# Cross-attention block followed by top-4 mixture-of-experts with a shared expert

A Trainium2 kernel in raw Bass, and a series of changes to it. Each change is traced through the code, then its result is given.

A software pipeline over 64 batch rows runs normalisation, cross-attention and routing on all engines, and the Pool queue scatters each token's four copies into `x_rows`, grouped by expert. Then 36 groups of 8 tiles of 128 rows pass through the experts: SP loads `xin`, PE runs `gate_up`, `down`, `turn_x` and `turn_h`, ACT runs `silu`, `evac` and `h_turned`, DVE runs `hidden`, `take_dest` and `result`, and Pool scatters `y_sb` into `y_rows`. The PSUM banks, `xT`, `sg`, `h` and `hT` alternate between two slots, while `xin`, `y_sb` and `didx` have eight. Last, a shared expert is computed in 16 chunks and combined on DVE with the gated rows of `y_rows`. There is no automatic synchronisation: every order between engines comes from explicit semaphore counts, four semaphores per tile stage or eight for the DMAs.

## The inputs

The reference program's inputs, by name, type and shape:

~~~text
x: float32 [64, 128, 128]
ctx_768: float32 [64, 77, 96]
g_xattn: float32 [1]
g_ffn: float32 [1]
L0_xattn_Wq: float32 [128, 128]
L0_xattn_bq: float32 [128]
L0_xattn_Wk: float32 [96, 128]
L0_xattn_bk: float32 [128]
L0_xattn_Wv: float32 [96, 128]
L0_xattn_bv: float32 [128]
L0_xattn_Wo: float32 [128, 128]
L0_xattn_bo: float32 [128]
L0_ffn_router_w: float32 [32, 128]
L0_ffn_router_bias: float32 [32]
L0_ffn_gate_w: float32 [32, 128, 128]
L0_ffn_up_w: float32 [32, 128, 128]
L0_ffn_down_w: float32 [32, 128, 128]
L0_ffn_sgate_w: float32 [512, 128]
L0_ffn_sup_w: float32 [512, 128]
L0_ffn_sdown_w: float32 [128, 512]
~~~

## The kernel

This version passes the check below. Parts that the changes do not touch are left out, as marked.

~~~python
from contextlib import ExitStack
import concourse.bass as bass
from concourse import mybir
F32 = mybir.dt.float32
BF16 = mybir.dt.bfloat16
U32 = mybir.dt.uint32
I32 = mybir.dt.int32
ALU = mybir.AluOpType
ACT = mybir.ActivationFunctionType
AX_X = mybir.AxisListType.X
B, T, D = 64, 128, 128
NKV, CKV = 77, 96
NH = 16
HD = D // NH
CLAMP = 10000.0
EPS = 1e-5
E, H = 32, 128
TOPK = 4
HS = 512
NS = HS // 128
TOKENS = B * T
CHUNKS = B // 4
ROW = D + 1
STRIDE = TOKENS + 128
DUMMY = E * STRIDE
XROWS = DUMMY + 128
TILES = 288
U3 = 8
TG = TILES // U3
PADS_SP = 20
NOWHERE = 1 << 20
C_ID, C_TRI, C_ONE, C_IOTA, C_EOFF, C_T, C_DEST, C_STEP, C_PADD, C_P, C_MASK, C_IND, C_END = (
    0, 128, 256, 384, 416, 448, 458, 462, 466, 467, 468, 472, 484)
W_Q, W_O, W_R, W_SG, W_SU, W_SD, W_END = 0, 128, 256, 288, 800, 1312, 1824
V_RB, V_BO, V_BQ, V_GX, V_GF, V_END = 0, 32, 160, 161, 162, 163
GH = 4
NG = NH // GH
GK = GH * NKV
CH = -(-GK // 128)
LASTCH = GK - 128 * (CH - 1)
FILLS = NG * CH // 4
GC = GH * HD + GH
GS = 4 * GC
PROBS = NG * GK + 128 * CH - GK
def build(nc, x, ctxT, wk, wv, wts, vecs, consts, gu, dn, out):
    x_rows = nc.dram_tensor("x_rows", (XROWS, ROW), F32).ap()
    y_rows = nc.dram_tensor("y_rows", (TOKENS * TOPK, D), F32).ap()
    row_dram = nc.dram_tensor("row_dram", (TG, U3), I32).ap()
    exp_dram = nc.dram_tensor("exp_dram", (TG, U3 + 2), I32).ap()
    with ExitStack() as stack:
        def sb(name, shape, dt=F32):
            return stack.enter_context(nc.sbuf_tensor(name, shape, dt))
        def sem(name):
            return stack.enter_context(nc.semaphore(name))
        def sems(name, n=2):
            return [sem(f"{name}{i}") for i in range(n)]
        cst = sb("cst", [128, C_END])
        w = sb("w", [128, W_END])
# ... lines 59 to 99 left out
        lg = sb("lg", [128, E])
        top = sb("top", [128, 8])
        ntop = sb("ntop", [128, 1])
        idx = sb("idx", [128, 8], U32)
# ... lines 104 to 145 left out
        ps = stack.enter_context(nc.psum_tensor("ps", [128, 8, 512], F32))
# ... lines 147 to 157 left out
        S = {n: sem(n) for n in names.split()}
# ... lines 159 to 164 left out
        xin_in, y_sent = sems("xin_in", U3), sems("y_sent", U3)
        xT_p, xT_d, gu_p, sg_d, h_d, hT_p, hT_d, dn_p, y_d, didx_d = (sems(n, 4) for n in (
            "xT_p", "xT_d", "gu_p", "sg_d", "h_d", "hT_p", "hT_d", "dn_p", "y_d", "didx_d"))
        yld_in, out_sent = sems("yld_in"), sems("out_sent")
        sg_p, ssg_d, hs_d, sy_p, take_d, acc_d = (sem(n) for n in ("sg_p", "ssg_d", "hs_d", "sy_p", "take_d", "acc_d"))
        def need(eng, s, count):
            if not isinstance(count, int) or count > 0:
                eng.wait_ge(s, count)
        passed = sem("passed")
        def need_first(eng, s, count):
            need(eng, s, count)
            if not isinstance(count, int):
                eng.sem_inc(passed, 1)
        def pipeline(eng, step):
            for i in range(-2, 4):
                step(i, i % 2, lambda k, i=i: 0 <= i + k < B)
            with eng.Fori(1, B // 4 - 1) as j:
                for u in range(4):
                    step(4 * j + u, u % 2, lambda k: True)
            for i in range(B - 4, B + 3):
                step(i, i % 2, lambda k, i=i: 0 <= i + k < B)
        def upto(m, u, each, slots=2):
            return each * ((m - u) // slots) if isinstance(m, int) else each // slots * (m - u)
        def counts(eng, j, last=0, dma=False):
            per_body, each = (1, 16) if dma else (U3 // 4, 1)
            return [each * (per_body * j + k) if isinstance(j, int) else eng.snap(each * (per_body * j + k))
                    for k in range(last + 1)]
        def tile_done(eng, places, n, u):
            need(eng, places[u % len(places)], n[u // len(places) + 1])
        def numbers(eng, table, j, n, top):
            return nc.values_load_multi_w_load_instructions(
                table[0:1, bass.ds(j * n, n)], engines=[eng.engine], min_val=0, max_val=top,
                                  skip_runtime_bounds_check_because="the table is computed within its bounds")[1]
        block = stack.enter_context(nc.Block())
        @block.sync
        def _(sp):
            sp.dma_start(cst[:, :], consts).then_inc(s_cst, 16)
            sp.dma_start(vec[:, :], vecs).then_inc(s_vec, 16)
            xv = x.rearrange("b t d -> t b d")
            at = 0
            for q, n in enumerate((2, 14, 16, 32)):
                sp.dma_start(x_all[:, at * D:(at + n) * D].rearrange("p (b d) -> p b d", d=D),
                             xv[:, at:at + n, :]).then_inc(s_x[q], 16)
                at += n
                if q == 0:
                    sp.dma_start(wk_sb[:, :], wk).then_inc(s_wkv, 16)
                    sp.dma_start(wv_sb[:, :], wv).then_inc(s_wkv, 16)
                    for m in range(2):
                        sp.dma_start(ctx_sb[:, m, :], ctxT[:, m * NKV:(m + 1) * NKV]).then_inc(ctx_in[m], 16)
                    sp.dma_start(w[:, :], wts).then_inc(s_w, 16)
            def step(i, u, has):
                if has(2) and not (isinstance(i, int) and i < 0):
                    need(sp, kv_p, i + 1)
                    sp.dma_start(ctx_sb[:, u, :], ctxT[:, bass.ds((i + 2) * NKV, NKV)]).then_inc(ctx_in[u], 16)
            sp.dma_start(w_gu[:, :], gu).then_inc(s_moe, 16)
            sp.dma_start(w_dn[:, :], dn).then_inc(s_moe, 16)
            pipeline(sp, step)
            sp.wait_ge(s_pad, 3)
            sp.wait_ge(t_basei, 1)
            sp.dma_start(x_rows[DUMMY:DUMMY + 128, :], pad[:, :]).then_inc(t_padded, 16)
            with sp.Fori(0, PADS_SP) as e:
                first = sp.value_load(basei[0:1, bass.ds(e, 1)], min_val=0, max_val=XROWS - 128)
                sp.dma_start(x_rows[bass.ds(first, 128), :], pad[:, :]).then_inc(t_padded, 16)
            sp.wait_ge(t_tab, 2)
            sp.dma_start(row_dram, tab_r[0:TG, :]).then_inc(t_store, 16)
# ... lines 230 to 238 left out
            def load_tiles(j):
                firsts = numbers(sp, rows_sb, j, U3, XROWS - 128)
                n = counts(sp, j - 1, U3 // 4) if not isinstance(j, int) or j else [0] * U3
                for u in range(U3):
                    tile_done(sp, didx_d, n, u)
                    sp.dma_start(xin[:, u, :], x_rows[bass.ds(firsts[u], 128), :]).then_inc(xin_in[u], 16)
            load_tiles(0)
            with sp.Fori(1, TG) as j:
                load_tiles(j)
            for u in range(U3):
# ... lines 249 to 251 left out
            def load_y(c, v):
                need(sp, acc_d, 4 * TOPK * (c - 1))
                sp.dma_start(yld[:, v, :, :, :].rearrange("p q k d -> p q (k d)"),
                             yv[:, bass.ds(4 * c, 4), :]).then_inc(yld_in[v], 16)
            def store(c, v):
                need(sp, acc_d, 4 * TOPK * (c + 1))
                sp.dma_start(outv[:, bass.ds(4 * c, 4), :], acc[:, v, 0, :, :]).then_inc(out_sent[v], 16)
            for v in range(2):
                load_y(v, v)
            with sp.Fori(0, CHUNKS // 2 - 1) as j:
                for v in range(2):
                    store(2 * j + v, v)
                    load_y(2 * j + v + 2, v)
            for v in range(2):
                store(CHUNKS - 2 + v, v)
            for v in range(2):
                sp.wait_ge(out_sent[v], 16 * (CHUNKS // 2))
        @block.gpsimd
        def _(pool):
            pool.wait_ge(s_cst, 16)
            nc.gpsimd.tensor_copy(dest[:, 1, :], cst[:, C_DEST:C_DEST + TOPK]).then_inc(s_dest0, 1)
            nc.gpsimd.memset(pad[:, 0:D], 0.0).then_inc(s_pad, 1)
            pool.wait_ge(s_pad, 1)
            nc.gpsimd.tensor_copy(pad[:, D:ROW].bitcast(U32), cst[:, C_PADD:C_PADD + 1]).then_inc(s_pad, 2)
            pool.wait_ge(s_b2g, 1)
            pool.wait_ge(s_dest0, 1)
            def step(i, u, has):
                o = 1 - u
                if isinstance(i, int) and i in (-2, 0, 2):
                    for q in {-2: (0,), 0: (1,), 2: (2, 3)}[i]:
                        pool.wait_ge(s_x[q], 16)
                if has(0):
                    need_first(pool, xn_d, i + 1)
                    xi = x_all[:, bass.ds(i * D, D)]
                    nc.gpsimd.tensor_tensor(xi, xi, bias2[:, :], ALU.add).then_inc(xb_d, 1)
                if has(2):
                    m = i + 2
                    need(pool, rs1_d, m + 1)
                    need(pool, xnT_p, m - 1)
                    need_first(pool, xn_d, m)
                    nc.gpsimd.tensor_tensor(xc[:, :], x_all[:, bass.ds(m * D, D)],
                                            mv1[:, u, 0:1].broadcast_to([128, D]), ALU.subtract).then_inc(xc_d, 1)
                    need(pool, xc_d, m + 1)
                    nc.gpsimd.tensor_tensor(xn[:, u, :], xc[:, :], rs1[:, u:u + 1].broadcast_to([128, D]),
                                            ALU.mult).then_inc(xn_d, 1)
                if has(-3):
                    m, v = i - 3, o
                    need(pool, slot_d, m + 1)
                    need_first(pool, dest_d, m)
                    nc.gpsimd.tensor_copy(payload[:, v, :, D:ROW].rearrange("p k o -> p (k o)").bitcast(U32),
                                          dest[:, 1 - v, :]).then_inc(pidx_d, 1)
                    need(pool, pidx_d, m + 1)
                    nc.gpsimd.tensor_tensor(dest[:, v, :], dest[:, 1 - v, :], cst[:, C_STEP:C_STEP + TOPK],
                                            ALU.add).then_inc(dest_d, 1)
                    for k in range(TOPK):
                        nc.gpsimd.indirect_dma_start(
                            x_rows, bass.IndirectOffsetOnAxis(ap=slot[:, v, k:k + 1], axis=0),
                            payload[:, v, k, :], None).then_inc(sent[v], 16)
            pipeline(pool, step)
            pool.wait_ge(t_padidx, 1)
            pool.wait_ge(s_pad, 3)
            for e in range(PADS_SP, E):
                nc.gpsimd.indirect_dma_start(x_rows, bass.IndirectOffsetOnAxis(ap=padidx[:, e:e + 1], axis=0),
                                             pad[:, :], None).then_inc(t_padded2, 16)
            def scatter(n, u):
                need_first(pool, y_d[u % 4], n[u // 4 + 1])
                nc.gpsimd.indirect_dma_start(
                    y_rows, bass.IndirectOffsetOnAxis(ap=didx[:, u:u + 1], axis=0), y_sb[:, u, :], None,
                    bounds_check=TOKENS * TOPK - 1, oob_is_err=False).then_inc(y_sent[u], 16)
            with pool.Fori(0, TG) as j:
                n = counts(pool, j, U3 // 4)
                for u in range(U3):
                    scatter(n, u)
        @block.scalar
        def _(act):
            act.wait_ge(s_vec, 16)
            nc.scalar.activation(tg[:, :], vec[:, V_GX:V_GF + 1], ACT.Tanh).then_inc(s_tg, 1)
            nc.scalar.mul(bq_s[:, :], vec[:, V_BQ:V_BQ + 1], HD ** -0.5).then_inc(s_bq, 1)
            nc.scalar.preload_act_table_set("natural_log_exp_and_others")
            act.wait_ge(s_bq, 1)
            act.wait_ge(s_eps, 1)
            act.wait_ge(s_zero, 3)
            def step(i, u, has):
                o = 1 - u
                def fill(f):
                    need(act, pt_p, FILLS * (i - 1) + f + 1)
                    need(act, pv_p, FILLS * (i - 2) + f + 1)
                    nc.scalar.copy(pT[:, f, :, :].rearrange("p a b -> p (a b)"), ps_p[:, :]).then_inc(pt_d, 1)
                if has(2):
                    m = i + 2
                    need(act, mv1_d, m + 1)
                    need(act, xn_d, m - 1)
                    nc.scalar.activation(lv1[:, u:u + 1], mv1[:, u, 1:2], ACT.Ln, bias=eps[:, :]).then_inc(lv1_d, 1)
                    need(act, lv1_d, m + 1)
                    nc.scalar.activation(rs1[:, u:u + 1], lv1[:, u:u + 1], ACT.Exp, scale=-0.5).then_inc(rs1_d, 1)
                def relu(n):
                    p = prob[:, u, 2 * n * GK:2 * (n + 1) * GK]
                    need(act, diff_d, 2 * i + n + 1)
                    nc.scalar.activation(p, p, ACT.Relu, scale=-1.0).then_inc(relu_d, 1)
                def exp(n):
                    p = prob[:, u, 2 * n * GK:2 * (n + 1) * GK]
                    need(act, relu_d, 2 * i + n + 1)
                    nc.scalar.activation(p, p, ACT.Exp, scale=-1.0).then_inc(exp_d, 1)
# ... lines 355 to 364 left out
                if has(-3):
                    need(act, ntop_d, i - 2)
                    need(act, gate_d, i - 3)
                    nc.scalar.activation(e4[:, :], top[:, 0:TOPK], ACT.Exp, bias=ntop[:, :],
                                         accum_out=se4[:, :]).then_inc(e4_d, 1)
                if has(-1):
# ... lines 371 to 396 left out
                    nc.scalar.copy(vt[:, o, 0:CH - 1, :, 0:GH * HD],
                                   ps_f[:, 0:(CH - 1) * D].rearrange("p (c g d) -> p c g d", c=CH - 1, g=NG)
                                   ).then_inc(vt_d, 1)
                    nc.scalar.copy(vt[0:LASTCH, o, CH - 1, :, 0:GH * HD],
                                   ps_f[0:LASTCH, (CH - 1) * D:CH * D].rearrange("p (g d) -> p g d", g=NG)
                                   ).then_inc(vt_d, 1)
                if has(-2):
                    need(act, x2T_p, i - 1)
                    need(act, lg_p, i - 2)
                    nc.scalar.copy(x2T[:, :], ps_b[:, 0:T]).then_inc(x2T_d, 1)
                    nc.scalar.copy(x2T_all[:, bass.ds((i - 2) * T, T)], ps_b[:, 0:T]).then_inc(x2Ta_d, 1)
                if has(0):
                    exp(1)
            pipeline(act, step)
            nc.scalar.preload_act_table(ACT.Silu)
            def evac(n, u):
                tile_done(act, xT_p, n, u)
                nc.scalar.copy(xT[:, u % 2, :], bank[u % 2][:, 0:128]).then_inc(xT_d[u % 4], 1)
            def silu(n, u):
                tile_done(act, gu_p, n, u)
                nc.scalar.activation(sg[:, u % 2, :], bank[2 + u % 2][:, 0:H], ACT.Silu).then_inc(sg_d[u % 4], 1)
            def h_turned(n, u):
                tile_done(act, hT_p, n, u)
                nc.scalar.copy(hT[:, u % 2, :], bank[4 + u % 2][:, 0:128]).then_inc(hT_d[u % 4], 1)
            def body(j, first=False, last=False):
                n = counts(act, j, U3 // 4 + 1)
                for u in range(U3):
                    silu(n, u)
                    if not (last and u >= U3 - 2):
                        evac(n, u + 2)
                    if not (first and u == 0):
                        h_turned(n, u - 1)
            for u in range(2):
                evac(counts(act, 0, 1), u)
            body(0, first=True)
            with act.Fori(1, TG - 1) as j:
                body(j)
            body(TG - 1, last=True)
            h_turned(counts(act, TG - 1, U3 // 4), U3 - 1)
            def ssilu(n, u):
                need(act, sg_p, 2 * n + 1)
                need(act, hs_d, n - 1)
                nc.scalar.activation(ssg[:, u % 2, :], bank[u % 2][:, :], ACT.Silu).then_inc(ssg_d, 1)
            for n in range(4):
                ssilu(n, n)
            with act.Fori(1, B // 4) as j:
                for u in range(4):
                    ssilu(4 * j + u, u)
        @block.vector
        def _(dve):
            nc.vector.memset(prob[:, :, NG * GK:PROBS], 0.0).then_inc(s_zero, 1)
            nc.vector.memzero(vt[:, :, :, :, :]).then_inc(s_zero, 1)
            nc.vector.memzero(qT[:, :, :, :]).then_inc(s_zero, 1)
            nc.vector.memset(eps[:, :], EPS).then_inc(s_eps, 1)
            dve.wait_ge(s_cst, 16)
            nc.vector.tensor_copy(tri[:, :], cst[:, C_TRI:C_TRI + 128]).then_inc(s_tri, 1)
            nc.vector.tensor_copy(ones[:, :], cst[:, C_ONE:C_ONE + 128]).then_inc(s_tri, 1)
            nc.vector.tensor_copy(base[:, 0, :], cst[:, C_EOFF:C_EOFF + E]).then_inc(s_base0, 1)
            dve.wait_ge(s_zero, 3)
            for n in range(2):
# ... lines 457 to 465 left out
            def step(i, u, has):
                o = 1 - u
                if isinstance(i, int) and i in (-2, 0, 2):
                    for q in {-2: (0,), 0: (1,), 2: (2, 3)}[i]:
                        dve.wait_ge(s_x[q], 16)
# ... lines 471 to 477 left out
                if has(2):
                    m = i + 2
                    nc.vector.bn_stats(st1[:, u, :], x_all[:, bass.ds(m * D, D)]).then_inc(st1_d, 1)
                if has(-2):
                    need(dve, rden_d, i - 1)
# ... lines 483 to 488 left out
                if has(2):
                    need(dve, xn_d, i + 1)
                    need_first(dve, st1_d, i + 3)
                    nc.vector.bn_aggr(mv1[:, u, :], st1[:, u, :]).then_inc(mv1_d, 1)
                def maxima(n):
                    need(dve, s_p, 2 * i + n + 1)
                    nc.vector.reduce_max(mx[:, 2 * GH * n:2 * GH * (n + 1)].rearrange("p (g a) -> p g a", a=GH),
                                         ps[:, 2 * n:2 * n + 2, 0:GK].rearrange("p g (a k) -> p g a k", k=NKV),
                                         AX_X).then_inc(mx_d, 1)
# ... lines 498 to 507 left out
                if has(-3):
# ... lines 509 to 511 left out
                    need(dve, lg_d, m + 1)
                    need_first(dve, e4_d, m)
                    nc.vector.max(top[:, :], lg[:, :]).then_inc(top_d, 1)
                    need(dve, top_d, m + 1)
                    nc.vector.tensor_scalar(ntop[:, :], top[:, 0:1], -1.0, None, ALU.mult).then_inc(ntop_d, 1)
                    nc.vector.max_index(idx[:, :], top[:, :], lg[:, :]).then_inc(idx_d, 1)
                if has(0):
                    maxima(1)
# ... lines 520 to 529 left out
                if has(0):
                    need(dve, mx_d, 2 * i + 2)
                    nc.vector.tensor_scalar(mxc[:, :], mx[:, :], -CLAMP, CLAMP, ALU.max, ALU.min).then_inc(mxc_d, 1)
                xi = x_all[:, bass.ds((i - 2) * D, D)] if has(-2) else None
                def difference(n):
                    nc.vector.scalar_tensor_tensor(
                        out=prob[:, u, 2 * n * GK:2 * (n + 1) * GK].rearrange("p (g a k) -> p g a k", g=2, a=GH),
                        in0=ps[:, 2 * n:2 * n + 2, 0:GK].rearrange("p g (a k) -> p g a k", k=NKV), scalar=-CLAMP,
                        in1=mxc[:, 2 * GH * n:2 * GH * (n + 1)].rearrange("p (g a) -> p g a", a=GH).unsqueeze(
                            3).broadcast_to([128, 2, GH, NKV]),
                        op0=ALU.max, op1=ALU.subtract).then_inc(diff_d, 1)
# ... lines 541 to 549 left out
                if has(-2):
                    need_first(dve, x1_d, i - 1)
                    nc.vector.bn_stats(st2[:, :], xi).then_inc(st2_d, 1)
                if has(-3):
# ... lines 554 to 559 left out
                if has(-2):
                    need_first(dve, st2_d, i - 1)
                    nc.vector.bn_aggr(mv2[:, :], st2[:, :]).then_inc(mv2_d, 1)
                if has(0):
# ... lines 564 to 576 left out
                if has(-3):
# ... lines 578 to 584 left out
                    need(dve, rse_d, m + 1)
                    nc.vector.tensor_scalar(gates[:, bass.ds(m * TOPK, TOPK)], e4[:, :], rse4[:, :], tg[:, 1:2],
                                            ALU.mult, ALU.mult).then_inc(gate_d, 1)
            pipeline(dve, step)
            steps = [0]
            def link(ins):
                steps[0] += 1
                ins.then_inc(t_step, 1)
                dve.wait_ge(t_step, steps[0])
            last = base[:, B % 2, :]
            dve.wait_ge(base_d, B)
            nc.vector.tensor_copy(basei[:, :], base[0:1, B % 2, :]).then_inc(t_basei, 1)
            nc.vector.tensor_scalar(padidx[:, :], last, cst[:, C_P:C_P + 1], None, ALU.add).then_inc(t_padidx, 1)
            link(nc.vector.tensor_tensor(cnt[:, :], last, cst[:, C_EOFF:C_EOFF + E], ALU.subtract))
            link(nc.vector.tensor_scalar(cnti[:, :], cnt[:, :], 127.0, None, ALU.add))
            link(nc.vector.tensor_single_scalar(ntilei[:, :], cnti[:, :], 7, ALU.logical_shift_right))
# ... lines 601 to 608 left out
            link(nc.vector.tensor_tensor(past[:, :, :], tnum.unsqueeze(2).broadcast_to(wide),
                                         ends[:, :].unsqueeze(1).broadcast_to(wide), ALU.is_ge))
            link(nc.vector.reduce_sum(et[:, :], past[:, :, :], AX_X))
            nc.vector.tensor_scalar(tab_e[:, :], et[:, :], float(E - 1), None, ALU.min).then_inc(t_tab, 1)
            half = [128, U3, E]
            link(nc.vector.tensor_scalar(valid[:, :], et[:, 2:], float(E), None, ALU.is_lt))
            link(nc.vector.tensor_tensor(oht[:, :, :], iota.unsqueeze(1).broadcast_to(half),
                                         et[:, 2:].unsqueeze(2).broadcast_to(half), ALU.is_equal))
            link(nc.vector.tensor_tensor(past[:, 0:U3, :], oht[:, :, :],
                                         adj[:, :].unsqueeze(1).broadcast_to(half), ALU.mult))
            link(nc.vector.reduce_sum(srow[:, :], past[:, 0:U3, :], AX_X))
            link(nc.vector.tensor_scalar(trow[:, :], tnum[:, 2:], 128.0, float(-DUMMY), ALU.mult, ALU.add))
            link(nc.vector.tensor_tensor(row2[:, :], trow[:, :], valid[:, :], ALU.mult))
            link(nc.vector.tensor_tensor(trow[:, :], row2[:, :], srow[:, :], ALU.add))
            nc.vector.tensor_scalar(tab_r[:, :], trow[:, :], float(DUMMY), None, ALU.add).then_inc(t_tab, 1)
            def hidden(n, u):
                tile_done(dve, sg_d, n, u)
                nc.vector.tensor_tensor(h[:, u % 2, :], sg[:, u % 2, :], bank[2 + u % 2][:, H:2 * H],
                                        ALU.mult).then_inc(h_d[u % 4], 1)
            def take_dest(n16, u):
                tile_done(dve, y_sent, n16, u - U3)
                nc.vector.tensor_copy(didx[:, u:u + 1], xin[:, u, D:ROW].bitcast(U32)).then_inc(didx_d[u % 4], 1)
            def result(n, u):
                tile_done(dve, dn_p, n, u)
                nc.vector.tensor_copy(y_sb[:, u % U3, :], bank[6 + u % 2][:, 0:D]).then_inc(y_d[u % 4], 1)
            def body(j, first=False):
                n, n16 = counts(dve, j, U3 // 4), counts(dve, j, dma=True)
                for u in range(U3):
                    if not (first and u < 2):
                        result(n, u - 2)
                    hidden(n, u)
                    take_dest(n16, u)
            body(0, first=True)
            with dve.Fori(1, TG) as j:
                body(j)
            for u in range(2):
                result(counts(dve, TG), u - 2)
            def shared_hidden(n, u):
                need(dve, ssg_d, n + 1)
                need(dve, sg_p, 2 * n + 2)
                need(dve, sy_p, 4 * (n - 1))
                nc.vector.tensor_tensor(hs[:, u % 2, :], ssg[:, u % 2, :], bank[2 + u % 2][:, :],
                                        ALU.mult).then_inc(hs_d, 1)
            def take(c, v):
                need(dve, out_sent[v], 8 * (c - v) if isinstance(c, int) else dve.snap(8 * (c - v)))
                for q in range(4):
                    need(dve, sy_p, 16 * c + 12 + q + 1)
                    nc.vector.scalar_tensor_tensor(out=acc[:, v, 0, q, :], in0=bank[4 + q][:, 0:D],
                                                   scalar=tg[:, 1:2], in1=x_all[:, bass.ds((4 * c + q) * D, D)],
                                                   op0=ALU.mult, op1=ALU.add).then_inc(take_d, 1)
            def combine(c, v, k):
                if k == 0:
                    need(dve, yld_in[v], 8 * (c - v) + 16)
                    need(dve, take_d, 4 * c + 4)
                else:
                    need(dve, acc_d, 4 * (TOPK * c + k))
                for q in range(4):
                    nc.vector.scalar_tensor_tensor(out=acc[:, v, (k + 1) % 2, q, :], in0=yld[:, v, q, k, :],
                                                   scalar=gates[:, bass.ds((4 * c + q) * TOPK + k, 1)],
                                                   in1=acc[:, v, k % 2, q, :], op0=ALU.mult,
                                                   op1=ALU.add).then_inc(acc_d, 1)
            for n in range(4):
                shared_hidden(n, n)
            for v in range(2):
                dve.wait_ge(yld_in[v], 16)
            def chunk(c, v):
                for u in range(4):
                    shared_hidden(4 * c + u, u)
                    if u == 0:
                        take(c - 1, 1 - v)
                    combine(c - 1, 1 - v, u)
            chunk(1, 1)
            with dve.Fori(1, CHUNKS // 2) as j:
                for v in range(2):
                    chunk(2 * j + v, v)
            take(CHUNKS - 1, 1)
            for k in range(TOPK):
                combine(CHUNKS - 1, 1, k)
        @block.tensor
        def _(pe):
            pe.wait_ge(s_cst, 16)
            pe.wait_ge(s_w, 16)
            pe.wait_ge(s_wkv, 32)
            pe.wait_ge(s_vec, 16)
            pe.wait_ge(s_tri, 2)
            pe.wait_ge(s_zero, 4)
            def step(i, u, has):
                o = 1 - u
                def turn(f):
                    m = i - 1
                    need(pe, exp_d, 2 * m + (1 if f == 0 else 2))
                    need(pe, pt_d, FILLS * m + f)
                    for n in range(4):
                        g, c = divmod(4 * f + n, CH)
                        at = g * GK + 128 * c
                        r = nc.tensor.transpose(ps_p[:, n * T:(n + 1) * T], prob[:, o, at:at + 128], ident)
                    r.then_inc(pt_p, 1)
                def context(f):
                    m = i - 1
                    need(pe, pt_d, FILLS * m + f + 1)
                    if f == 0:
                        need(pe, vt_d, 2 * (m + 1))
                        need(pe, on_d, m)
                    for n in range(4):
                        g, c = divmod(4 * f + n, CH)
                        near = min(max(g - 1, 0), NG - 3)
                        at = g * GS - (g - near) * GC
                        r = nc.tensor.matmul(ps_o[:, at:at + 3 * GC], pT[:, f, n, :],
                                             vt[:, o, c, near:near + 3, :].rearrange("p g c -> p (g c)"),
                                             start=c == 0, stop=c == CH - 1)
                    r.then_inc(pv_p, 1)
                def keys_values():
                    if has(1):
                        m = i + 1
                        need(pe, ctx_in[o], upto(m, o, 16) + 16)
                        need(pe, vt_d, 2 * m)
                        for n, wkv in enumerate((wk_sb, wv_sb)):
                            r = nc.tensor.matmul(ps_f[:, n * NKV:(n + 1) * NKV], wkv[:, :], ctx_sb[:, o, :],
                                                 start=True, stop=True)
                        r.then_inc(kv_p, 1)
# ... lines 729 to 732 left out
                for g in range(NG):
                    if g == 2:
                        keys_values()
                    if g == 2 and has(-3):
                        need(pe, x2Ta_d, i - 2)
                        nc.tensor.matmul(ps_b[:, 0:E], x2T[:, :], w[:, W_R:W_R + E], start=True,
                                         stop=True).then_inc(lg_p, 1)
                    if g == 2 and has(-1):
                        turn(0)
                    if g == 2 and has(0):
                        need(pe, diff_d, 2 * i)
                    if has(0):
# ... lines 745 to 767 left out
                if has(-3):
                    m = i - 3
                    need(pe, oh_d, m + 1)
                    need(pe, x1_d, m + 2 if has(-2) else 0)
                    for n, lhs in enumerate((tri, ones)):
                        for k in range(TOPK):
# ... lines 774 to 788 left out
                if has(-1):
                    context(2)
                if has(-2):
                    need(pe, x2_d, i - 1)
                    need(pe, base_d, i - 2)
                    nc.tensor.transpose(ps_b[:, 0:T], payload[:, u, 0, 0:D], ident).then_inc(x2T_p, 1)
            pipeline(pe, step)
            pe.wait_ge(s_moe, 32)
            pe.wait_ge(t_load, 32)
            def turn_x(n16, u):
                tile_done(pe, xin_in, n16, u)
                nc.tensor.transpose(bank[u % 2][:, 0:128], xin[:, u % U3, 0:D], ident).then_inc(xT_p[u % 4], 1)
            def gate_up(n, u, e):
                tile_done(pe, xT_d, n, u)
                nc.tensor.matmul(bank[2 + u % 2][:, 0:2 * H], xT[:, u % 2, :], w_gu[:, bass.ds(e * (2 * H), 2 * H)],
                                 start=True, stop=True).then_inc(gu_p[u % 4], 1)
            def turn_h(n, u):
                tile_done(pe, h_d, n, u)
                nc.tensor.transpose(bank[4 + u % 2][:, 0:128], h[:, u % 2, :], ident).then_inc(hT_p[u % 4], 1)
            def down(n, u, e):
                tile_done(pe, hT_d, n, u)
                nc.tensor.matmul(bank[6 + u % 2][:, 0:D], hT[:, u % 2, :], w_dn[:, bass.ds(e * D, D)], start=True,
                                 stop=True).then_inc(dn_p[u % 4], 1)
            def tiles(j, first=False, last=False):
                es = numbers(pe, exps_sb, j, U3 + 2, E - 1)
                n, n16 = counts(pe, j, U3 // 4), counts(pe, j, 2, dma=True)
                for u in range(U3):
                    gate_up(n, u, es[u + 2])
                    if not (first and u < 2):
                        down(n, u - 2, es[u])
                    if not (last and u >= U3 - 2):
                        turn_x(n16, u + 2)
                    if not (first and u == 0):
                        turn_h(n, u - 1)
                return es
            for u in range(2):
                turn_x(counts(pe, 0, 1, dma=True), u)
            tiles(0, first=True)
            with pe.Fori(1, TG - 1) as j:
                tiles(j)
            es = tiles(TG - 1, last=True)
            n = counts(pe, TG - 1, U3 // 4)
            turn_h(n, U3 - 1)
            down(n, U3 - 2, es[U3])
            down(n, U3 - 1, es[U3 + 1])
            for u in range(4):
                pe.wait_ge(y_d[u], TILES // 4)
            pe.wait_ge(x2Ta_d, B)
            def shared_up(c, n, u):
                need(pe, ssg_d, n - 1)
                need(pe, hs_d, n - 1)
                for which, (at, bk) in enumerate(((W_SG, u % 2), (W_SU, 2 + u % 2))):
                    nc.tensor.matmul(bank[bk][:, :], w[:, at + 128 * u:at + 128 * (u + 1)],
                                     x2T_all[:, bass.ds(c * 512, 512)], start=True, stop=True).then_inc(sg_p, 1)
            def shared_down(n, u):
                need(pe, hs_d, n + 1)
                for q in range(4):
                    if u == 0:
                        need(pe, take_d, n - 4 + q + 1)
                    nc.tensor.matmul(bank[4 + q][:, 0:D], hs[:, u % 2, q * 128:(q + 1) * 128],
                                     w[:, W_SD + 128 * u:W_SD + 128 * (u + 1)], start=u == 0,
                                     stop=u == NS - 1).then_inc(sy_p, 1)
            shared_up(0, 0, 0)
            for u in range(1, 4):
                shared_up(0, u, u)
                shared_down(u - 1, u - 1)
            with pe.Fori(1, B // 4) as c:
                for u in range(4):
                    shared_up(c, 4 * c + u, u)
                    shared_down(4 * c + u - 1, (u - 1) % 4)
            shared_down(B - 1, 3)
def kernel(**inp):
    import numpy as np
    import concourse.bacc as bacc
    from concourse.bass_utils import run_bass_kernel_spmd as run
    def arr(name):
        return np.asarray(inp[name])
    def rep(v):
        return np.broadcast_to(v, (128, v.size))
# ... lines 868 to 900 left out
    aps = [nc.dram_tensor(f"in_{k}", v.shape, mybir.dt.from_np(v.dtype), kind="ExternalInput").ap()
           for k, v in ins.items()]
    out = nc.dram_tensor("out", (B, T, D), F32, kind="ExternalOutput").ap()
# ... lines 904 to 907 left out
~~~

## The check

Each version is built for the chip and then run in the instruction-level simulator with its race detector on. The run must end, and the outputs must be finite and agree with the reference within bounds. A version can fail by a data race (a PSUM bank conflict among them), a semaphore race, a deadlock, NaN or inf, wrong values, a read of memory that it has not written, or a refusal by the build. The simulator fills memory that was never written with NaN and refuses most reads of bytes that still belong to an earlier tile.

## Change 1, to the kernel above

~~~diff
--- before.py
+++ after.py
@@ -650,7 +650,7 @@
                 nc.vector.tensor_tensor(hs[:, u % 2, :], ssg[:, u % 2, :], bank[2 + u % 2][:, :],
                                         ALU.mult).then_inc(hs_d, 1)
             def take(c, v):
-                need(dve, out_sent[v], 8 * (c - v) if isinstance(c, int) else dve.snap(8 * (c - v)))
+                need(dve, out_sent[v], 8 * (c - v))
                 for q in range(4):
                     need(dve, sy_p, 16 * c + 12 + q + 1)
                     nc.vector.scalar_tensor_tensor(out=acc[:, v, 0, q, :], in0=bank[4 + q][:, 0:D],
@@ -678,9 +678,11 @@
                         take(c - 1, 1 - v)
                     combine(c - 1, 1 - v, u)
             chunk(1, 1)
-            with dve.Fori(1, CHUNKS // 2) as j:
-                for v in range(2):
-                    chunk(2 * j + v, v)
+            chunk(2, 0)
+            with dve.Fori(1, CHUNKS // 2 - 1) as j:
+                chunk(2 * j + 1, 1)
+                chunk(2 * j + 2, 0)
+            chunk(CHUNKS - 1, 1)
             take(CHUNKS - 1, 1)
             for k in range(TOPK):
                 combine(CHUNKS - 1, 1, k)
~~~

The change drops the `dve.snap` around the `out_sent` count in `take`, and regroups the vector engine's `chunk` calls so that the loop body handles an odd chunk and then an even one, with `chunk(2, 0)` and `chunk(CHUNKS - 1, 1)` outside it. Two things are to be checked: whether each chunk runs once with its own slot, and whether each `out_sent[v]` wait covers the store that last read `acc[:, v]`.

`CHUNKS` is 64 / 4 = 16. The calls are `chunk(1, 1)`, `chunk(2, 0)`, a loop with j = 1 to 6, and `chunk(CHUNKS - 1, 1)`. The loop gives chunks 3, 5, ..., 13 slot 1 and chunks 4, 6, ..., 14 slot 0. Each `chunk(c, v)` takes and combines chunk c - 1 in slot 1 - v, and the tail does chunk 15 in slot 1. Chunks 0 to 15 are therefore each handled once, in order, in the slot of their parity.

`store` reads `acc[:, v, 0, :, :]` and adds 16 to `out_sent[v]`. Before chunk c, slot v has had (c - v) / 2 stores, so `8 * (c - v)` is their full total. `take(0, 0)` and `take(1, 1)` pass the integer 0, which `need` skips, and no store precedes them. Both takes in the loop wait for 16j. Chunks 14 and 15 wait for 112, which is seven stores.

The count is an expression of the loop variable, like `16 * c + 12 + q + 1`, which the next wait hands over without a snap. Every write to `acc[:, v, 0]` follows the store that read it.

Verdict: it passes the check.

Result: the version passed the check.

## Change 2, on top of change 1

~~~diff
--- before.py
+++ after.py
@@ -314,7 +314,8 @@
                 nc.gpsimd.indirect_dma_start(x_rows, bass.IndirectOffsetOnAxis(ap=padidx[:, e:e + 1], axis=0),
                                              pad[:, :], None).then_inc(t_padded2, 16)
             def scatter(n, u):
-                need_first(pool, y_d[u % 4], n[u // 4 + 1])
+                if u % 2 == 0:
+                    need_first(pool, y_d[(u + 1) % 4], n[(u + 1) // 4 + 1])
                 nc.gpsimd.indirect_dma_start(
                     y_rows, bass.IndirectOffsetOnAxis(ap=didx[:, u:u + 1], axis=0), y_sb[:, u, :], None,
                     bounds_check=TOKENS * TOPK - 1, oob_is_err=False).then_inc(y_sent[u], 16)
~~~

The change makes `scatter` wait only at even `u`, on the `y_d` count of tile `u + 1`, and issue the scatter of the odd tile without a wait. Two things are to be checked: whether the `y_d` increment of tile `u + 1` implies that `y_sb` and `didx` of both tiles are written, and whether `result` for tile `u + 1` can finish without the `y_sent[u]` increment of the delayed scatter.

With `n = counts(pool, j, U3 // 4)`, the wait asks the semaphore of tile u + 1 for 2j + 1 at u = 0, 2 and for 2j + 2 at u = 4, 6. That is the increment of `result` for tile u + 1 of group j. On DVE a pass runs `result(n, u - 2)`, `hidden(n, u)`, `take_dest(n16, u)`. The `result` of tile u therefore stands one pass earlier, with `hidden` and `take_dest` of tile u + 2 in between, and both tiles' `take_dest` are earlier still. Only for the last pair of the run are the two `result` calls adjacent. VectorE's queue is strict FIFO. `y_sb` and `didx` of both tiles are written.

`result` itself waits only for `dn_p`. On DVE `y_sent` is waited for in `take_dest`, at 16j, for the tile eight earlier. The scatter of tile u is released by `result` in DVE pass u + 3, and its first waiter is `take_dest` in pass u + 8. The last pair is released by the two `result` calls after the loop. No wait circles back.

Verdict: it passes the check.

Result: the version passed the check.

## Change 3, to the kernel above

~~~diff
--- before.py
+++ after.py
@@ -814,12 +814,12 @@
                 n, n16 = counts(pe, j, U3 // 4), counts(pe, j, 2, dma=True)
                 for u in range(U3):
                     gate_up(n, u, es[u + 2])
+                    if not (first and u == 0):
+                        turn_h(n, u - 1)
+                    if not (last and u >= U3 - 2):
+                        turn_x(n16, u + 2)
                     if not (first and u < 2):
                         down(n, u - 2, es[u])
-                    if not (last and u >= U3 - 2):
-                        turn_x(n16, u + 2)
-                    if not (first and u == 0):
-                        turn_h(n, u - 1)
                 return es
             for u in range(2):
                 turn_x(counts(pe, 0, 1, dma=True), u)
@@ -830,6 +830,7 @@
             n = counts(pe, TG - 1, U3 // 4)
             turn_h(n, U3 - 1)
             down(n, U3 - 2, es[U3])
+            tile_done(pe, y_d, n, U3 - 3)
             down(n, U3 - 1, es[U3 + 1])
             for u in range(4):
                 pe.wait_ge(y_d[u], TILES // 4)
~~~

The change moves `turn_h` and `turn_x` ahead of `down` in the tensor engine's tile loop and adds a `y_d` wait before the last `down`. Two things are to be checked: whether the waits of PE, ACT and DVE form no cycle with `evac` still ahead of `h_turned`, and whether every `down` into `bank[6 + u % 2]` follows the `result` that reads the bank's previous tile.

PE pass u waits for `xT_d` of tile u (`evac`, ACT pass u - 2), `h_d` of tile u - 1 (`hidden`, DVE pass u - 1), an `xin` load, and `hT_d` of tile u - 2 (`h_turned`, ACT pass u - 1). ACT pass u waits for `gate_up`, `turn_x` and `turn_h` of PE pass u. DVE pass u waits for `down` of PE pass u, `silu` of ACT pass u, and a `y_sent` eight tiles old. PE thus needs only earlier passes of ACT and DVE, with `evac` ahead of `h_turned` or not, and no cycle closes.

`down` of tile u - 2 writes `bank[6 + u % 2]`, last read by `result` of tile u - 4, the first instruction of DVE pass u - 2. The `turn_h` ahead of it has waited for `hidden` of tile u - 1, four instructions later on a strict FIFO queue. `turn_h` of tile u - 1 itself writes the bank that `h_turned` of tile u - 3 reads, and `down` of tile u - 3 waited for that `hT_d` count in PE pass u - 1.

After the loop, `turn_h(n, U3 - 1)` waits for `hidden` of tile 7, behind the `result` of tiles 4 and 5. The `y_d[1]` wait asks for 70 + 2 = 72, which `result` of tile 5 supplies from a `down` already issued. Both last writes are ordered.

Verdict: it passes the check.

Result: the version passed the check.

## Change 4, on top of change 2

~~~diff
--- before.py
+++ after.py
@@ -191,10 +191,10 @@
                     for k in range(last + 1)]
         def tile_done(eng, places, n, u):
             need(eng, places[u % len(places)], n[u // len(places) + 1])
-        def numbers(eng, table, j, n, top):
+        def numbers(eng, numbers_sb, at, n, top):
             return nc.values_load_multi_w_load_instructions(
-                table[0:1, bass.ds(j * n, n)], engines=[eng.engine], min_val=0, max_val=top,
-                                  skip_runtime_bounds_check_because="the table is computed within its bounds")[1]
+                numbers_sb[0:1, bass.ds(at, n)], engines=[eng.engine], min_val=0, max_val=top,
+                skip_runtime_bounds_check_because="the table is computed within its bounds")[1]
         block = stack.enter_context(nc.Block())
         @block.sync
         def _(sp):
@@ -423,10 +423,10 @@
                 n = counts(act, j, U3 // 4 + 1)
                 for u in range(U3):
                     silu(n, u)
+                    if not (first and u == 0):
+                        h_turned(n, u - 1)
                     if not (last and u >= U3 - 2):
                         evac(n, u + 2)
-                    if not (first and u == 0):
-                        h_turned(n, u - 1)
             for u in range(2):
                 evac(counts(act, 0, 1), u)
             body(0, first=True)
@@ -635,10 +635,10 @@
             def body(j, first=False):
                 n, n16 = counts(dve, j, U3 // 4), counts(dve, j, dma=True)
                 for u in range(U3):
+                    hidden(n, u)
+                    take_dest(n16, u)
                     if not (first and u < 2):
                         result(n, u - 2)
-                    hidden(n, u)
-                    take_dest(n16, u)
             body(0, first=True)
             with dve.Fori(1, TG) as j:
                 body(j)
@@ -817,12 +817,12 @@
                 n, n16 = counts(pe, j, U3 // 4), counts(pe, j, 2, dma=True)
                 for u in range(U3):
                     gate_up(n, u, es[u + 2])
+                    if not (first and u == 0):
+                        turn_h(n, u - 1)
+                    if not (last and u >= U3 - 2):
+                        turn_x(n16, u + 2)
                     if not (first and u < 2):
                         down(n, u - 2, es[u])
-                    if not (last and u >= U3 - 2):
-                        turn_x(n16, u + 2)
-                    if not (first and u == 0):
-                        turn_h(n, u - 1)
                 return es
             for u in range(2):
                 turn_x(counts(pe, 0, 1, dma=True), u)
@@ -833,6 +833,7 @@
             n = counts(pe, TG - 1, U3 // 4)
             turn_h(n, U3 - 1)
             down(n, U3 - 2, es[U3])
+            tile_done(pe, y_d, n, U3 - 3)
             down(n, U3 - 1, es[U3 + 1])
             for u in range(4):
                 pe.wait_ge(y_d[u], TILES // 4)
~~~

The change reorders the tile steps on ACT, DVE and PE, adds a `y_d` wait before the last `down`, and makes `numbers` slice its table at `at` instead of `j * n`. Two things are to be checked: whether every `down` follows the `result` that last read its `bank[6 + u % 2]`, and whether each caller of `numbers` passes the element offset of its group in `rows_sb` or `exps_sb`.

PE pass u runs `turn_h(n, u - 1)` ahead of `down(n, u - 2, es[u])`. `turn_h` waits for `hidden` of tile u - 1 in DVE pass u - 1, and `result` of tile u - 4, the bank's last reader, ends DVE pass u - 2. After the loop `turn_h` covers tile 4's `result`, and the wait for 72 on `y_d[1]` covers tile 5's. The banks are ordered.

`numbers` now slices `bass.ds(at, n)`, yet its callers are unchanged: `numbers(sp, rows_sb, j, U3, XROWS - 128)` and `numbers(pe, exps_sb, j, U3 + 2, E - 1)` pass the group number. Group j lies at entry 8j or 10j but is read at j. For j = 0 to 35, `firsts` takes entries 0 to 42, which is 43 of 288.

Each tile has 128 rows, so the scatters reach at most 43 * 128 = 5504 of the 32768 rows of `y_rows`. The 16 `load_y` loads, 2048 rows each, also read rows never written, which hold the simulator's NaN. The misread expert numbers would show only in the values compared after the run, so the NaN is met first.

Verdict: it produces NaN or inf.

Result: the version produced NaN or inf.

~~~text
NonfiniteError: y_rows has 220160 nan elements, 83.984375%
~~~

## Change 5, on top of change 2

~~~diff
--- before.py
+++ after.py
@@ -817,12 +817,12 @@
                 n, n16 = counts(pe, j, U3 // 4), counts(pe, j, 2, dma=True)
                 for u in range(U3):
                     gate_up(n, u, es[u + 2])
+                    if not (first and u == 0):
+                        turn_h(n, u - 1)
+                    if not (last and u >= U3 - 2):
+                        turn_x(n16, u + 2)
                     if not (first and u < 2):
                         down(n, u - 2, es[u])
-                    if not (last and u >= U3 - 2):
-                        turn_x(n16, u + 2)
-                    if not (first and u == 0):
-                        turn_h(n, u - 1)
                 return es
             for u in range(2):
                 turn_x(counts(pe, 0, 1, dma=True), u)
@@ -833,6 +833,7 @@
             n = counts(pe, TG - 1, U3 // 4)
             turn_h(n, U3 - 1)
             down(n, U3 - 2, es[U3])
+            tile_done(pe, y_d, n, U3 - 3)
             down(n, U3 - 1, es[U3 + 1])
             for u in range(4):
                 pe.wait_ge(y_d[u], TILES // 4)
~~~

The change issues `turn_h` and then `turn_x` before `down` in `tiles`, and adds a `y_d` wait before the tensor engine's last `down`. Two things are to be checked: whether `turn_h` writes `bank[4 + u % 2]` only after `h_turned` has read the earlier tile there, and whether `down` overwrites `bank[6 + u % 2]` only after `result` has copied the earlier tile out.

`turn_h` of tile u - 1 writes the bank that `h_turned` of tile u - 3 reads before adding to `hT_d`. `down` of tile u - 3, last in PE pass u - 1, waits for that very count, and the Trainium skill's TensorE page has matmuls start and complete in program order. In pass 3, `turn_h` of tile 2 thus stands behind `down` of tile 0, which waited for `hT_d[0]` at 1. The same order means that `hT_p` of tile u - 1 implies `down` has finished with its `hT` slot before `h_turned` refills it.

`down` of tile u - 2 writes the bank read by `result` of tile u - 4, the first instruction of DVE pass u - 2. The `turn_h` in the same PE pass has waited for `hidden` of tile u - 1, four instructions later on DVE's strict FIFO queue. That `hidden` waits for `silu` of pass u - 1, and the `result` queued ahead of it for `down` of PE pass u - 1, so the earlier `turn_h` blocks nothing.

After the loop, `hidden` of tile 7 stands behind the `result` of tiles 4 and 5. The wait for 72 on `y_d[1]` is for tile 5, whose `down` PE issued in pass 7, so it ends.

Verdict: it passes the check.

Result: the version passed the check.
